# A change to a kernel

A Trainium2 kernel in Tile for eight cores. Each change is traced through the code before it is run; then its result is given, and at the end why.

## The inputs

From the reference program:

~~~python
kernel_name = 'mk_macaron_d1_jaxref_r8_b718cc'
~~~

The reference program's inputs, by name, type and shape, before any split over the cores:

~~~text
L0_attn_x: bfloat16 [8, 256, 128]
L0_attn_W_q: bfloat16 [128, 128]
L0_attn_W_k: bfloat16 [128, 128]
L0_attn_W_v: bfloat16 [128, 128]
L0_attn_W_o: bfloat16 [128, 128]
L0_ffn_gate_w: bfloat16 [8, 128]
L0_ffn_shared_gate: bfloat16 [256, 128]
L0_ffn_shared_up: bfloat16 [256, 128]
L0_ffn_shared_down: bfloat16 [128, 256]
L0_ffn_r_gate: bfloat16 [8, 256, 128]
L0_ffn_r_up: bfloat16 [8, 256, 128]
L0_ffn_r_down: bfloat16 [8, 128, 256]
~~~

## The kernel

This version passes the check below.

~~~python
import math
import numpy as np
import concourse.bass as bass
from concourse import mybir
A = mybir.AluOpType
F = mybir.ActivationFunctionType
X = mybir.AxisListType.X
BF = mybir.dt.bfloat16
F16 = mybir.dt.float16
F32 = mybir.dt.float32
U32 = mybir.dt.uint32
H = 128
NE = 8
EPS = 1e-5
SAFE = (70.0 * 8.0**0.5) ** 2
GROUPS = [list(range(8))]
ET = mybir.EngineType
def input_shard_spec():
    return {"L0_attn_x": (("core_a", "core_b", "hbm"), None, None)}
def _tables():
    import ml_dtypes
    d = np.arange(H) % 8
    freq = np.exp(-math.log(10000.0) * (2.0 * (d // 2)) / 8.0)
    col = np.arange(256)
    pos = 2 * (col % 128) + col // 128
    ang = freq[:, None] * pos[None, :]
    c = np.cos(ang)
    s = np.sin(ang) * np.where(d % 2 == 0, -1.0, 1.0)[:, None]
    sc = 8.0**-0.25
    cs = np.stack([c * sc, c * sc, s * sc, s * sc], axis=1).reshape(H, 4 * 256)
    i = np.arange(H)
    ident = np.eye(H)
    swap = np.eye(H)[i ^ 1]
    block = (i[:, None] // 8 == i[None, :] // 8).astype(np.float64)
    idt = np.concatenate([ident, swap, block], axis=1)
    jm = np.zeros((H, 4))
    for j in range(4):
        jm[:, j] = (np.arange(H) % 32) // 8 == j
    cols = np.concatenate([np.arange(H)[:, None], np.zeros((H, 1)), jm, np.full((H, 2), -0.5)], axis=1)
    idt = np.concatenate([idt, cols], axis=1)
    return idt.astype(ml_dtypes.bfloat16), cs.astype(ml_dtypes.bfloat16)
class Ctx:
    pass
def kernel(tc, ins, outs):
    nc = tc.nc
    V, S, P, T = nc.vector, nc.scalar, nc.gpsimd, nc.tensor
    out = outs[0]
    id_np, cs_np = _tables()
    id_d = nc.inline_tensor(id_np, name="mk_const_id")
    cb_d = nc.inline_tensor(cs_np, name="mk_const_cs")
    with tc.sbuf_pool(name="w", bufs=1) as wp:
        k = Ctx()
        def wt(name, shape, dt=BF):
            return wp.tile(shape, dt, name=name)
        k.x = wt("x", [128, 2, H])
        idt = wt("idt", [128, 392])
        cb = wt("cb", [128, 1024])
        cf = wt("cf", [128, 8], F32)
        gw = wt("gw", [8, H])
        sgn = wt("sgn", [128, 2, 128])
        sun = wt("sun", [128, 2, 128])
        sdn = wt("sdn", [128, 256])
        wn = wt("wn", [128, 4, 128])
        sgT = wt("sgT", [128, 1, 256])
        suT = wt("suT", [128, 1, 256])
        sdT = wt("sdT", [128, 2, 128])
        rgT = wt("rgT", [128, 1, 2048])
        ruT = wt("ruT", [128, 1, 2048])
        rdT = wt("rdT", [128, 2, 1024])
        wT = wt("wT", [128, 4, 128])
        xin = ins["L0_attn_x"][:, :, :].rearrange("b t h -> (b t) h")
        nc.sync.dma_start(out=k.x[:], in_=xin.rearrange("(p j) h -> p j h", j=2))
        def tr(t, ap):
            nc.sync.dma_start_transpose(out=t[:], in_=ap)
        nc.scalar.dma_start(out=idt[:], in_=id_d[:, :])
        P.dma_start(out=gw[:], in_=ins["L0_ffn_gate_w"][:, :])
        tr(ruT, ins["L0_ffn_r_up"][:, :, :].rearrange("e f h -> (e f) h"))
        nc.sync.dma_start(out=sgn[:], in_=ins["L0_ffn_shared_gate"][:, :].rearrange("(f p) h -> p f h", p=128))
        nc.sync.dma_start(out=sun[:], in_=ins["L0_ffn_shared_up"][:, :].rearrange("(f p) h -> p f h", p=128))
        nc.sync.dma_start(out=sdn[:], in_=ins["L0_ffn_shared_down"][:, :])
        tr(rgT, ins["L0_ffn_r_gate"][:, :, :].rearrange("e f h -> (e f) h"))
        tr(rdT, ins["L0_ffn_r_down"][:, :, :].rearrange("e h f -> (e h) f"))
        for i, w in enumerate("qkvo"):
            nc.sync.dma_start(out=wn[:, i], in_=ins["L0_attn_W_" + w][:, :])
        nc.sync.dma_start(out=cb[:], in_=cb_d[:, :])
        ident = idt[:, 0:128]
        swap = idt[:, 128:256]
        block = idt[:, 256:384]
        ctab = cb[:, 0:512].rearrange("p (a t) -> p a t", a=2)
        stab = cb[:, 512:1024].rearrange("p (a t) -> p a t", a=2)
        iotap = cf[:, 0:1]
        jmask = cf[:, 2:6]
        mh = wt("mh", [128, 2], F32)
        V.memset(mh[:], -0.5)
        mhalf = mh[:]
        wqT, wkT, wvT, woT = (wT[:, i] for i in range(4))
        junk = wt("junk", [128, 512])
        V.memset(junk[:], 0.0)
        preload = wt("preload", [128, 1], F32)
        S.activation(preload[:], junk[:, 0:1], F.Silu)
        ones = wt("ones", [128, 128])
        V.memset(ones[:], 1.0)
        vaug = wt("vaug", [128, 2, 16, 9])
        V.memset(vaug[:], 1.0)
        iota = wt("iota", [128, 1024], F16)
        P.iota(iota[:], pattern=[[1, 1024]], base=0, channel_multiplier=0, allow_small_or_imprecise_dtypes=True)
        gwT = wt("gwT", [128, 8])
        nsg = wt("nsg", [128, 8], F32)
        gwc = wt("gwc", [8, 128], F32)
        gws = wt("gws", [8, 1], F32)
        gwn = wt("gwn", [8, 2, 128])
        gwT2 = wt("gwT2", [128, 2, 8])
        wog = wt("wog", [128, 2, 8])
        wsw = wt("wsw", [128, 2, 128])
        m8b = wt("m8b", [128, 2, 8], F32)
        lgs = wt("lgs", [128, 2, 8], F32)
        ixb_ = wt("ixb_", [128, 2, 8], U32)
        def warm(dst, n, rhs=None):
            for _ in range(n):
                T.matmul(
                    dst, lhsT=junk[:, 0:128], rhs=junk[:] if rhs is None else rhs,
                    start=True, stop=True, skip_group_check=True,
                )
        def stats(sp, xt, n):
            st = sp.tile([128, 2, 6], F32, name=f"st{n}")
            mv = sp.tile([128, 2, 2], F32, name=f"mv{n}")
            rs = sp.tile([128, 2], F32, name=f"rs{n}")
            nmr = sp.tile([128, 2], F32, name=f"nmr{n}")
            ve = sp.tile([128, 2], F32, name=f"ve{n}")
            for j in range(2):
                V.bn_stats(st[:, j], xt[:, j])
            for j in range(2):
                V.bn_aggr(mv[:, j], st[:, j])
            V.tensor_scalar(ve[:], mv[:, :, 1], EPS, None, A.add)
            P.tensor_tensor(rs[:], ve[:], mhalf, A.pow)
            return mv, rs, nmr
        def normed(sp, xt, mv, rs, nmr, n):
            y = sp.tile([128, 2, H], BF, name=f"y{n}")
            V.scalar_tensor_tensor(nmr[:], mv[:, :, 0], -1.0, rs[:], A.mult, A.mult)
            for j in range(2):
                S.activation(y[:, j], xt[:, j], F.Identity, bias=nmr[:, j : j + 1], scale=rs[:, j : j + 1])
            return y
        def pick(lg, m8, ix):
            for j in range(2):
                V.max(m8[:, j], lg[:, j])
            for j in range(2):
                V.max_index(ix[:, j], m8[:, j], lg[:, j])
        def ffn(xt, n, out_dt, lgin=None):
            first = n == 1
            with tc.sbuf_pool(name=f"f{n}", bufs=1) as sp, tc.psum_pool(name=f"fp{n}", bufs=1, reuse_waits="tile") as pp:
                def ps(name, tag, shape, dt=F32):
                    bufs = {"misc": 1, "gu": 6, "acc": 1}[tag]
                    return pp.tile(shape, dt, name=f"{name}{n}", tag=tag, bufs=bufs)
                def sb(name, shape, dt=BF):
                    return sp.tile(shape, dt, name=f"{name}{n}")
                acc = ps("acc", "acc", [128, 2, 256])
                accf = acc[:].rearrange("p j t -> p (j t)")
                if first:
                    m8, ix = sb("m8", [128, 2, 8], F32), sb("ix", [128, 2, 8], U32)
                    warm(accf, 5)
                    px = ps("px", "gu", [128, 2, 128], BF)
                    xT = sb("xT", [128, 2, 128])
                    for j in range(2):
                        T.transpose(px[:, j], xt[:, j], ident)
                    S.copy(xT[:], px[:])
                    pg = ps("pg", "misc", [128, 8], BF)
                    T.transpose(pg[:], gw[:], ident[0:8, 0:8])
                    warm(accf, 1)
                else:
                    m8, ix = m8b, ixb_
                mv, rs, nmr = stats(sp, xt, n)
                if not first:
                    pick(lgin, m8, ix)
                if first:
                    V.tensor_copy(cf[:], idt[:, 384:392])
                    V.tensor_copy(gwT[:], pg[:])
                    center_gate()
                    lg = ps("lg", "gu", [128, 3, 8])
                    for j in range(2):
                        T.matmul(lg[:, j], lhsT=xT[:, j], rhs=gwT[:], start=True, stop=True)
                    T.matmul(lg[:, 2], lhsT=ones[:], rhs=gwT[:], start=True, stop=True)
                    L = sb("L", [128, 2, 8], F32)
                    V.tensor_scalar(nsg[:], lg[:, 2], -1.0, None, A.mult)
                    for j in range(2):
                        V.scalar_tensor_tensor(L[:, j], nsg[:], mv[:, j, 0:1], lg[:, j], A.mult, A.add)
                    pick(L, m8, ix)
                key = sb("key", [128, 2], F32)
                idf = sb("idf", [128, 2], F32)
                z = sb("z", [128, 2], F32)
                th = sb("th", [128, 2], F32)
                rss = sb("rss", [128, 2], F32)
                D = sb("D", [128, 2, 1024])
                def onehot(q, j):
                    c = slice(q * 512, q * 512 + 512)
                    eng = P if (q, j) == (1, 1) and not first else V
                    eng.tensor_scalar(D[:, j, c], iota[:, c], key[:, j : j + 1], None, A.is_equal)
                def gate_score():
                    V.tensor_tensor(z[:], m8[:, :, 0], rs[:], A.mult)
                    S.activation(th[:], z[:], F.Tanh, scale=0.5)
                    return normed(sp, xt, mv, rs, nmr, n)
                if first:
                    y = gate_score()
                V.tensor_scalar(key[:], ix[:, :, 0], 128.0, iotap, A.mult, A.add)
                V.tensor_copy(idf[:], ix[:, :, 0])
                onehot(0, 0)
                if not first:
                    y = gate_score()
                onehot(0, 1)
                onehot(1, 0)
                onehot(1, 1)
                V.scalar_tensor_tensor(rss[:], th[:], 1.0, rs[:], A.add, A.mult)
                ys = sb("ys", [128, 2, H])
                for j in range(2):
                    V.tensor_scalar(ys[:, j], xt[:, j], mv[:, j, 0:1], rss[:, j : j + 1], A.subtract, A.mult)
                if first:
                    warm(accf, 3)
                    p1 = ps("p1", "gu", [128, 7, 128], BF)
                    for f in range(2):
                        T.transpose(p1[:, f], sgn[:, f], ident)
                        T.transpose(p1[:, 2 + f], sun[:, f], ident)
                        T.transpose(p1[:, 4 + f], sdn[:, f * 128 : f * 128 + 128], ident)
                    S.copy(sgT[:, 0], p1[:, 0:2].rearrange("p a b -> p (a b)"))
                    S.copy(suT[:, 0], p1[:, 2:4].rearrange("p a b -> p (a b)"))
                    for i in range(2):
                        T.transpose(p1[:, 6, i * 8 : i * 8 + 8], gwn[:, i], ident[0:8, 0:8])
                    late["p1"] = p1
                warm(accf, 3, D[:, 1, 0:512])
                warm(accf, 2, D[:, 1, 512:1024])
                pT = ps("pT", "misc", [128, 2, 128], BF)
                yT = sb("yT", [128, 2, 128])
                for j in range(2):
                    T.transpose(pT[:, j], y[:, j], ident)
                S.copy(yT[:], pT[:])
                yTf = yT[:].rearrange("p j t -> p (j t)")
                xe = sb("gu", [128, NE, 2, 128])
                def gather(q):
                    for j in range(2):
                        pe = ps("pe", "gu", [128, 4, 128])
                        T.matmul(pe[:], lhsT=ys[:, j], rhs=D[:, j, q * 512 : q * 512 + 512], start=True, stop=True)
                        dst = xe[:, q * 4 : q * 4 + 4, j]
                        if j == 0:
                            S.activation(dst, pe[:], F.Copy, scale=0.5)
                        else:
                            V.tensor_scalar(dst, pe[:], 0.5, None, A.mult)
                dg = sb("dg", [128, 2, 128])
                for j in range(2):
                    V.tensor_scalar(dg[:, j], ident, idf[:, j : j + 1], None, A.mult)
                gather(0)
                gather(1)
                ixs = sb("ixs", [128, 256])
                M = sb("M", [128, NE, 256])
                ixb = ps("ixb", "misc", [128, 2, 128])
                for j in range(2):
                    T.matmul(ixb[:, j], lhsT=ones[:], rhs=dg[:, j], start=True, stop=True)
                S.copy(ixs[:], ixb[:].rearrange("p j t -> p (j t)"))
                pool_e = (6, 7)
                for e in range(NE):
                    eng = P if e in pool_e else V
                    eng.tensor_scalar(M[:, e], ixs[:], float(e), None, A.is_equal)
                gs = ps("gs", "gu", [128, 2, 256])
                us = ps("us", "gu", [128, 2, 256])
                for f in range(2):
                    T.matmul(gs[:, f], lhsT=sgT[:, 0, f * 128 : f * 128 + 128], rhs=yTf, start=True, stop=True)
                for f in range(2):
                    T.matmul(us[:, f], lhsT=suT[:, 0, f * 128 : f * 128 + 128], rhs=yTf, start=True, stop=True)
                ss = sb("ss", [128, 2, 256])
                us_ = sb("us_", [128, 2, 256])
                hs = sb("hs", [128, 2, 256])
                S.activation(ss[:], gs[:], F.Silu)
                S.copy(us_[:], us[:])
                P.tensor_tensor(hs[:], ss[:], us_[:], A.mult)
                def expand(w, f):
                    t = ps("r", "gu", [128, 256])
                    for e in range(NE):
                        c = e * 256 + f * 128
                        T.matmul(
                            t[:], lhsT=w[:, 0, c : c + 128], rhs=xe[:, e].rearrange("p j t -> p (j t)"),
                            start=(e == 0), stop=(e == NE - 1),
                        )
                    return t
                h = sb("h", [128, 2, 256])
                sg = sb("sg", [128, 2, 256])
                hm = sb("hm", [128, NE, 2, 256])
                def down(w, lh, last=False):
                    for j in range(2):
                        T.matmul(
                            acc[:, j, 0:128], lhsT=lh[:, j * 128 : j * 128 + 128], rhs=w,
                            start=down.first, stop=last, skip_group_check=True,
                        )
                        down.first = False
                down.first = True
                order = [0, 1, 6, 2, 3, 4, 7, 5]
                for f in range(2):
                    g = expand(rgT, f)
                    S.activation(sg[:, f], g[:], F.Silu)
                    if f == 0:
                        if first:
                            S.copy(sdT[:], late["p1"][:, 4:6])
                            S.copy(gwT2[:].rearrange("p a e -> p (a e)"), late["p1"][:, 6, 0:16])
                    u = expand(ruT, f)
                    if f == 1:
                        for e in order:
                            down(rdT[:, 0, e * 128 : e * 128 + 128], hm[:, e, 0])
                        for fs in range(2):
                            down(sdT[:, fs], hs[:, fs])
                    V.tensor_tensor(h[:, f], sg[:, f], u[:], A.mult)
                    for e in order:
                        eng = P if e in pool_e else V
                        eng.tensor_tensor(hm[:, e, f], h[:, f], M[:, e], A.mult)
                for e in order:
                    down(rdT[:, 1, e * 128 : e * 128 + 128], hm[:, e, 1], e == order[-1])
                if first:
                    prep_late(ps)
                xo = wt(f"xo{n}", [128, 2, H], out_dt)
                V.scalar_tensor_tensor(xo[:], acc[:, :, 0:128], 0.5, xt[:], A.mult, A.add)
            return xo
        late = {}
        def prep_late(ps):
            p2 = ps("p2", "gu", [128, 4, 128], BF)
            p3 = ps("p3", "gu", [128, 2, 128])
            for i in range(4):
                T.transpose(p2[:, i], wn[:, i], ident)
            for i in range(2):
                T.matmul(p3[:, i], lhsT=wn[:, i], rhs=swap, start=True, stop=True)
            S.activation(preload[:], ones[:, 0:1], F.Exp)
            S.copy(wT[:], p2[:])
            S.copy(wsw[:], p3[:])
        def center_gate():
            V.tensor_reduce(gws[:], gw[:], X, A.add)
            P.tensor_scalar(gws[:], gws[:], 1.0 / H, None, A.mult)
            P.tensor_tensor(gwc[:], gw[:], gws[:].broadcast_to([8, 128]), A.subtract)
            P.tensor_copy(gwn[:, 0], gwc[:])
            P.tensor_tensor(gwn[:, 1], gwc[:], gwn[:, 0], A.subtract)
        def attn(xt):
            n = 2
            with tc.sbuf_pool(name="at", bufs=1) as sp, tc.psum_pool(name="ap", bufs=1, reuse_waits="tile") as pp:
                def sb(name, shape, dt=BF):
                    return sp.tile(shape, dt, name=f"a_{name}")
                def ps(name, tag, shape, dt=F32):
                    return pp.tile(shape, dt, name=f"p_{name}", tag=tag, bufs={"s": 3, "m": 2}[tag])
                t1, t2, q, sq = (sb(nm, [128, 2, 256]) for nm in ("t1", "t2", "q", "sq"))
                km = sb("km", [128, 4, 256])
                E = sb("E", [128, 4, 4, 2, 256])
                a = sb("a", [128, 2, H])
                mv, rs, nmr = stats(sp, xt, n)
                pab = [ps(f"pab{i}", "s", [128, 2, 256]) for i in range(2)]
                junkp = ps("junk", "s", [128, 512])[:]
                pw = ps("wog", "m", [128, 8])
                pT = ps("yT", "m", [128, 2, 128], BF)
                yT = sb("yT", [128, 2, 128])
                y = sb("y", [128, 2, H])
                warm(junkp, 5)
                for i in range(2):
                    T.matmul(pw[:], lhsT=wn[:, 3], rhs=gwT2[:, i], start=(i == 0), stop=(i == 1))
                V.tensor_copy(wog[:, 0], pw[:])
                V.tensor_tensor(wog[:, 1], pw[:], wog[:, 0], A.subtract)
                for j in range(2):
                    V.tensor_scalar(y[:, j], xt[:, j], mv[:, j, 0:1], rs[:, j : j + 1], A.subtract, A.mult)
                warm(junkp, 5)
                for j in range(2):
                    T.transpose(pT[:, j], y[:, j], ident)
                V.tensor_copy(yT[:], pT[:])
                yTf = yT[:].rearrange("p j t -> p (j t)")
                for i, w in enumerate((wqT, wkT)):
                    T.matmul(pab[0][:, i], lhsT=w, rhs=yTf, start=True, stop=True)
                for i in range(2):
                    T.matmul(pab[1][:, i], lhsT=wsw[:, i], rhs=yTf, start=True, stop=True)
                pv = ps("pv", "m", [128, 2, 128])
                for j in range(2):
                    T.matmul(pv[:, j], lhsT=yT[:, j], rhs=wvT, start=True, stop=True)
                S.activation(sq[:], pab[0][:], F.Square)
                n2 = ps("n2", "m", [128, 2, 256])
                T.matmul(n2[:].rearrange("p a t -> p (a t)"), lhsT=block, rhs=sq[:].rearrange("p a t -> p (a t)"), start=True, stop=True)
                S.copy(vaug[:, :, :, 0:8], pv[:].rearrange("p j (h d) -> p j h d", d=8))
                V.tensor_tensor(t2[:], stab, pab[1][:], A.mult)
                V.tensor_tensor(t1[:], ctab, pab[0][:], A.mult)
                nm2 = sb("nm2", [128, 2], F32)
                safe = sb("safe", [128, 1], F32)
                safeb = sb("safeb", [128, 1])
                V.tensor_reduce(nm2[:], n2[:], X, A.max)
                V.tensor_tensor(q[:], t1[:], t2[:], A.add)
                V.tensor_scalar(safe[:], nm2[:, 0:1], nm2[:, 1:2], SAFE, A.mult, A.is_le)
                for j in range(4):
                    V.tensor_scalar(km[:, j], q[:, 1], jmask[:, j : j + 1], safe[:], A.mult, A.mult)
                V.tensor_copy(safeb[:], safe[:])
                o = ps("o", "m", [128, 2, 16, 9])
                begun = [True]
                def scores(j, gp):
                    st = ps("st", "s", [128, 2, 2, 256])
                    for i in range(2):
                        for gg in range(2):
                            r = 32 * (2 * gp + gg)
                            T.matmul(
                                st[:, gg, i], lhsT=km[r : r + 32, j, i * 128 : i * 128 + 128],
                                rhs=q[r : r + 32, 0], start=True, stop=True, tile_position=(r, 0),
                            )
                    if (j, gp) == (3, 1):
                        for gg in range(2):
                            S.activation(E[:, j, 2 * gp + gg], st[:, gg], F.Exp)
                    else:
                        S.activation(E[:, j, 2 * gp : 2 * gp + 2], st[:], F.Exp)
                def values(j, gp):
                    for gg in range(2):
                        g = 2 * gp + gg
                        for lt in range(2):
                            for i in range(2):
                                T.matmul(
                                    o[:, lt, 4 * g + j], lhsT=E[:, j, g, i, lt * 128 : lt * 128 + 128],
                                    rhs=vaug[:, i, 4 * g + j], start=begun[0], stop=(i == 1), skip_group_check=True,
                                )
                                begun[0] = False
                units = [(j, gp) for j in range(4) for gp in range(2)]
                for u in range(2):
                    scores(*units[u])
                hi = sb("xhi", [128, 2, 128])
                lo = sb("xlo", [128, 2, 128])
                xT = sb("xT", [128, 4, 128])
                flag = sb("flag", [1, 1], mybir.dt.int32)
                for u in range(8):
                    if u + 2 < 8:
                        scores(*units[u + 2])
                    if u == 0:
                        V.tensor_copy(hi[:], xt[:])
                        V.tensor_tensor(lo[:], xt[:], hi[:], A.subtract)
                    if u == 2:
                        pf = ps("flag", "m", [1, 1])
                        T.matmul(pf[:], lhsT=safeb[:], rhs=ones[:, 0:1], start=True, stop=True)
                        V.tensor_scalar(flag[:], pf[:], 128.0, None, A.subtract)
                    if u == 3:
                        px = ps("px", "m", [128, 4, 128], BF)
                        for j in range(2):
                            T.transpose(px[:, j], hi[:, j], ident)
                            T.transpose(px[:, 2 + j], lo[:, j], ident)
                        V.tensor_copy(xT[:], px[:])
                    values(*units[u])
                lg = ps("lg", "m", [128, 2, 8])
                lgf = [True]
                def lmm(j, lhsT, rhs, stop=False):
                    T.matmul(lg[:, j], lhsT=lhsT, rhs=rhs, start=lgf[0], stop=stop, skip_group_check=True)
                    lgf[0] = False
                for j in range(2):
                    lmm(j, xT[:, j], gwT2[:, 0])
                    lmm(j, xT[:, j], gwT2[:, 1])
                    lmm(j, xT[:, 2 + j], gwT2[:, 0])
                ri = sb("ri", [128, 2, 16], F32)
                V.reciprocal(ri[:], o[:, :, :, 8])
                V.tensor_tensor(
                    a[:].rearrange("p j (h d) -> p j h d", d=8), o[:, :, :, 0:8],
                    ri[:, :, :, None].broadcast_to([128, 2, 16, 8]), A.mult,
                )
                rv = nc.values_load(flag[:], min_val=-128, max_val=0)
                with tc.If(rv < 0):
                    exact(sb, ps, q, a)
                S.activation(preload[:], junk[:, 0:1], F.Silu)
                pT = ps("aT", "s", [128, 2, 128], BF)
                aT = sb("aT", [128, 2, 128])
                for j in range(2):
                    T.transpose(pT[:, j], a[:, j], ident)
                V.tensor_copy(aT[:], pT[:])
                po = ps("wo", "s", [128, 2, 128])
                for j in range(2):
                    T.matmul(po[:, j], lhsT=aT[:, j], rhs=woT, start=True, stop=True)
                for j in range(2):
                    lmm(j, aT[:, j], wog[:, 0])
                    lmm(j, aT[:, j], wog[:, 1], True)
                junkp = ps("warm", "s", [128, 2, 256])
                warm(junkp[:].rearrange("p a b -> p (a b)"), 6)
                xo = wt("x2", [128, 2, H], F32)
                V.tensor_tensor(xo[:], xt[:], po[:], A.add)
                S.copy(lgs[:], lg[:])
            return xo
        def exact(sb, ps, q, a):
            kh = sb("xkh", [128, 256])
            o = sb("xo", [128, 2, 16, 9], F32)
            nm = sb("xnm", [128, 1], F32)
            pr = sb("xpr", [128, 2, 128])
            prT = sb("xprT", [128, 2, 128])
            ri = sb("xri", [128, 2, 16], F32)
            with tc.For_i(0, 16) as hd:
                V.tensor_tensor(kh[:], q[:, 1], block[:, bass.ds(hd * 8, 1)].broadcast_to([128, 256]), A.mult)
                for lt in range(2):
                    st = ps("xst", "s", [128, 256])
                    T.matmul(st[:], lhsT=q[:, 0, lt * 128 : lt * 128 + 128], rhs=kh[:], start=True, stop=True)
                    V.tensor_reduce(nm[:], st[:], X, A.max, negate=True)
                    S.activation(pr[:], st[:].rearrange("p (i t) -> p i t", i=2), F.Exp, bias=nm[:])
                    pt = ps("xpt", "s", [128, 2, 128], BF)
                    for i in range(2):
                        T.transpose(pt[:, i], pr[:, i], ident)
                    V.tensor_copy(prT[:], pt[:])
                    po = ps("xpo", "s", [128, 9])
                    for i in range(2):
                        T.matmul(
                            po[:], lhsT=prT[:, i], rhs=vaug[:, i, bass.ds(hd, 1), :].rearrange("p a d -> p (a d)"),
                            start=(i == 0), stop=(i == 1),
                        )
                    V.tensor_copy(o[:, lt, bass.ds(hd, 1), :].rearrange("p a d -> p (a d)"), po[:])
            V.reciprocal(ri[:], o[:, :, :, 8])
            V.tensor_tensor(
                a[:].rearrange("p j (h d) -> p j h d", d=8), o[:, :, :, 0:8],
                ri[:, :, :, None].broadcast_to([128, 2, 16, 8]), A.mult,
            )
        with tc.manual_schedule(engines={ET.PE, ET.Activation, ET.DVE, ET.Pool}):
            x1 = ffn(k.x, 1, F32)
            x2 = attn(x1)
            x3 = ffn(x2, 3, BF, lgs)
            gate = P.nop()
        tc.hold_ready_signals(GROUPS, gate.ins)
        every = wt("every", [128, 8, 256])
        with tc.collective(replica_groups=GROUPS, shared_outs=[every[:]], sems=1) as cc:
            (recv,) = cc.sems
            cc.remote_dma_broadcast_einops(
                every[:], x3[:].rearrange("p j h -> p (j h)"), remote_sem=recv, repeat="R p f -> S p R f"
            )
            cc.wait_inc(recv, 16, acquire=[every[:]])
        nc.sync.dma_start(out=out[:, :, :].rearrange("r (p j) h -> p r (j h)", j=2), in_=every[:])
~~~

## The check

Each version is built for the chip and then run in the instruction-level simulator with its race detector on. The run must end, and the outputs must be finite and agree with the reference within bounds. A version can fail by a data race, a semaphore race, a deadlock, NaN or inf, wrong values, a read of memory that it has not written, or a refusal by the build. The simulator fills memory that was never written with NaN and refuses most reads of bytes that still belong to an earlier tile. Tile gives a tile its slot at its first write; tiles of one tag take their slots in the order in which the code first writes them, while other ready work may be reordered; a deadlock over slots is found when the kernel is built.

## Change 1, to the kernel above

~~~diff
--- before.py
+++ after.py
@@ -12,6 +12,8 @@
 H = 128
 NE = 8
 EPS = 1e-5
+CAP = 64
+NS = NE * CAP
 SAFE = (70.0 * 8.0**0.5) ** 2
 GROUPS = [list(range(8))]
 ET = mybir.EngineType
@@ -29,33 +31,34 @@
     sc = 8.0**-0.25
     cs = np.stack([c * sc, c * sc, s * sc, s * sc], axis=1).reshape(H, 4 * 256)
     i = np.arange(H)
-    ident = np.eye(H)
+    jm = np.stack([i % 32 // 8 == j for j in range(4)], axis=1)
+    slots = np.tile(CAP * np.arange(NE), (H, 2))
+    experts = np.tile(np.arange(NE), (H, 1))
+    id1 = np.concatenate([np.eye(H), jm, experts, slots], axis=1)
     swap = np.eye(H)[i ^ 1]
-    block = (i[:, None] // 8 == i[None, :] // 8).astype(np.float64)
-    idt = np.concatenate([ident, swap, block], axis=1)
-    jm = np.zeros((H, 4))
-    for j in range(4):
-        jm[:, j] = (np.arange(H) % 32) // 8 == j
-    cols = np.concatenate([np.arange(H)[:, None], np.zeros((H, 1)), jm, np.full((H, 2), -0.5)], axis=1)
-    idt = np.concatenate([idt, cols], axis=1)
-    return idt.astype(ml_dtypes.bfloat16), cs.astype(ml_dtypes.bfloat16)
+    block = i[:, None] // 8 == i[None, :] // 8
+    before = i[:, None] < i[None, :]
+    id2 = np.concatenate([before, block, swap], axis=1)
+    return [t.astype(ml_dtypes.bfloat16) for t in (id1, id2, cs)]
 class Ctx:
     pass
 def kernel(tc, ins, outs):
     nc = tc.nc
     V, S, P, T = nc.vector, nc.scalar, nc.gpsimd, nc.tensor
     out = outs[0]
-    id_np, cs_np = _tables()
-    id_d = nc.inline_tensor(id_np, name="mk_const_id")
+    id1_np, id2_np, cs_np = _tables()
+    id1_d = nc.inline_tensor(id1_np, name="mk_const_id1")
+    id2_d = nc.inline_tensor(id2_np, name="mk_const_id2")
     cb_d = nc.inline_tensor(cs_np, name="mk_const_cs")
     with tc.sbuf_pool(name="w", bufs=1) as wp:
         k = Ctx()
         def wt(name, shape, dt=BF):
             return wp.tile(shape, dt, name=name)
         k.x = wt("x", [128, 2, H])
-        idt = wt("idt", [128, 392])
+        id1 = wt("id1", [128, 156])
+        id2 = wt("id2", [128, 384])
         cb = wt("cb", [128, 1024])
-        cf = wt("cf", [128, 8], F32)
+        cf = wt("cf", [128, 12], F32)
         gw = wt("gw", [8, H])
         sgn = wt("sgn", [128, 2, 128])
         sun = wt("sun", [128, 2, 128])
@@ -72,24 +75,27 @@
         nc.sync.dma_start(out=k.x[:], in_=xin.rearrange("(p j) h -> p j h", j=2))
         def tr(t, ap):
             nc.sync.dma_start_transpose(out=t[:], in_=ap)
-        nc.scalar.dma_start(out=idt[:], in_=id_d[:, :])
+        nc.scalar.dma_start(out=id1[:], in_=id1_d[:, :])
+        nc.sync.dma_start(out=id2[:], in_=id2_d[:, :])
         P.dma_start(out=gw[:], in_=ins["L0_ffn_gate_w"][:, :])
-        tr(ruT, ins["L0_ffn_r_up"][:, :, :].rearrange("e f h -> (e f) h"))
         nc.sync.dma_start(out=sgn[:], in_=ins["L0_ffn_shared_gate"][:, :].rearrange("(f p) h -> p f h", p=128))
         nc.sync.dma_start(out=sun[:], in_=ins["L0_ffn_shared_up"][:, :].rearrange("(f p) h -> p f h", p=128))
         nc.sync.dma_start(out=sdn[:], in_=ins["L0_ffn_shared_down"][:, :])
+        tr(ruT, ins["L0_ffn_r_up"][:, :, :].rearrange("e f h -> (e f) h"))
         tr(rgT, ins["L0_ffn_r_gate"][:, :, :].rearrange("e f h -> (e f) h"))
         tr(rdT, ins["L0_ffn_r_down"][:, :, :].rearrange("e h f -> (e h) f"))
         for i, w in enumerate("qkvo"):
             nc.sync.dma_start(out=wn[:, i], in_=ins["L0_attn_W_" + w][:, :])
         nc.sync.dma_start(out=cb[:], in_=cb_d[:, :])
-        ident = idt[:, 0:128]
-        swap = idt[:, 128:256]
-        block = idt[:, 256:384]
+        ident = id1[:, 0:128]
+        slot0 = id1[:, 140:156]
+        before = id2[:, 0:128]
+        block = id2[:, 128:256]
+        swap = id2[:, 256:384]
         ctab = cb[:, 0:512].rearrange("p (a t) -> p a t", a=2)
         stab = cb[:, 512:1024].rearrange("p (a t) -> p a t", a=2)
-        iotap = cf[:, 0:1]
-        jmask = cf[:, 2:6]
+        jmask = cf[:, 0:4]
+        experts = cf[:, 4:12]
         mh = wt("mh", [128, 2], F32)
         V.memset(mh[:], -0.5)
         mhalf = mh[:]
@@ -102,8 +108,8 @@
         V.memset(ones[:], 1.0)
         vaug = wt("vaug", [128, 2, 16, 9])
         V.memset(vaug[:], 1.0)
-        iota = wt("iota", [128, 1024], F16)
-        P.iota(iota[:], pattern=[[1, 1024]], base=0, channel_multiplier=0, allow_small_or_imprecise_dtypes=True)
+        iota = wt("iota", [128, NS], F16)
+        P.iota(iota[:], pattern=[[1, NS]], base=0, channel_multiplier=0, allow_small_or_imprecise_dtypes=True)
         gwT = wt("gwT", [128, 8])
         nsg = wt("nsg", [128, 8], F32)
         gwc = wt("gwc", [8, 128], F32)
@@ -172,7 +178,7 @@
                 if not first:
                     pick(lgin, m8, ix)
                 if first:
-                    V.tensor_copy(cf[:], idt[:, 384:392])
+                    V.tensor_copy(cf[:], id1[:, 128:140])
                     V.tensor_copy(gwT[:], pg[:])
                     center_gate()
                     lg = ps("lg", "gu", [128, 3, 8])
@@ -184,79 +190,67 @@
                     for j in range(2):
                         V.scalar_tensor_tensor(L[:, j], nsg[:], mv[:, j, 0:1], lg[:, j], A.mult, A.add)
                     pick(L, m8, ix)
-                key = sb("key", [128, 2], F32)
-                idf = sb("idf", [128, 2], F32)
+                oh = sb("oh", [128, 2, 8])
+                sel = sb("sel", [128, 2, 8], F32)
+                slot = sb("slot", [128, 2], F32)
+                over = sb("over", [128, 1], F32)
+                flag = sb("flag", [1, 1], mybir.dt.int32)
                 z = sb("z", [128, 2], F32)
                 th = sb("th", [128, 2], F32)
                 rss = sb("rss", [128, 2], F32)
-                D = sb("D", [128, 2, 1024])
-                def onehot(q, j):
-                    c = slice(q * 512, q * 512 + 512)
-                    eng = P if (q, j) == (1, 1) and not first else V
-                    eng.tensor_scalar(D[:, j, c], iota[:, c], key[:, j : j + 1], None, A.is_equal)
-                def gate_score():
-                    V.tensor_tensor(z[:], m8[:, :, 0], rs[:], A.mult)
-                    S.activation(th[:], z[:], F.Tanh, scale=0.5)
-                    return normed(sp, xt, mv, rs, nmr, n)
+                D = sb("D", [128, 2, NS])
+                ys = sb("ys", [128, 2, H])
+                V.tensor_tensor(
+                    oh[:], experts[:, None, :].broadcast_to([128, 2, 8]), ix[:, :, 0:1].broadcast_to([128, 2, 8]), A.is_equal
+                )
+                pos = ps("pos", "misc", [128, 3, 8])
+                ohf = oh[:].rearrange("p j e -> p (j e)")
+                posf = pos[:, 0:2].rearrange("p j e -> p (j e)")
+                T.matmul(posf, lhsT=ident, rhs=slot0, start=True, stop=False, skip_group_check=True)
+                T.matmul(posf, lhsT=before, rhs=ohf, start=False, stop=False, skip_group_check=True)
+                T.matmul(pos[:, 1], lhsT=ones[:], rhs=oh[:, 0], start=False, stop=True, skip_group_check=True)
+                for j in range(2):
+                    T.matmul(pos[:, 2], lhsT=ones[:], rhs=oh[:, j], start=False, stop=(j == 1), skip_group_check=True)
+                V.tensor_tensor(z[:], m8[:, :, 0], rs[:], A.mult)
+                S.activation(th[:], z[:], F.Tanh, scale=0.5)
+                y = normed(sp, xt, mv, rs, nmr, n)
+                V.tensor_tensor(sel[:], oh[:], pos[:, 0:2], A.mult)
+                V.tensor_reduce(slot[:], sel[:], X, A.add)
+                V.tensor_reduce(over[:], pos[:, 2], X, A.max)
+                for j in range(2):
+                    V.tensor_scalar(D[:, j], iota[:], slot[:, j : j + 1], None, A.is_equal)
+                V.scalar_tensor_tensor(rss[:], th[:], 1.0, rs[:], A.add, A.mult)
+                for j in range(2):
+                    V.tensor_scalar(ys[:, j], xt[:, j], mv[:, j, 0:1], rss[:, j : j + 1], A.subtract, A.mult)
+                V.tensor_scalar(flag[:], over[0:1], float(CAP), None, A.subtract)
                 if first:
-                    y = gate_score()
-                V.tensor_scalar(key[:], ix[:, :, 0], 128.0, iotap, A.mult, A.add)
-                V.tensor_copy(idf[:], ix[:, :, 0])
-                onehot(0, 0)
-                if not first:
-                    y = gate_score()
-                onehot(0, 1)
-                onehot(1, 0)
-                onehot(1, 1)
-                V.scalar_tensor_tensor(rss[:], th[:], 1.0, rs[:], A.add, A.mult)
-                ys = sb("ys", [128, 2, H])
-                for j in range(2):
-                    V.tensor_scalar(ys[:, j], xt[:, j], mv[:, j, 0:1], rss[:, j : j + 1], A.subtract, A.mult)
-                if first:
-                    warm(accf, 3)
                     p1 = ps("p1", "gu", [128, 7, 128], BF)
                     for f in range(2):
                         T.transpose(p1[:, f], sgn[:, f], ident)
                         T.transpose(p1[:, 2 + f], sun[:, f], ident)
                         T.transpose(p1[:, 4 + f], sdn[:, f * 128 : f * 128 + 128], ident)
+                    for i in range(2):
+                        T.transpose(p1[:, 6, i * 8 : i * 8 + 8], gwn[:, i], ident[0:8, 0:8])
                     S.copy(sgT[:, 0], p1[:, 0:2].rearrange("p a b -> p (a b)"))
                     S.copy(suT[:, 0], p1[:, 2:4].rearrange("p a b -> p (a b)"))
-                    for i in range(2):
-                        T.transpose(p1[:, 6, i * 8 : i * 8 + 8], gwn[:, i], ident[0:8, 0:8])
-                    late["p1"] = p1
-                warm(accf, 3, D[:, 1, 0:512])
-                warm(accf, 2, D[:, 1, 512:1024])
+                warm(accf, 2, D[:, 0])
                 pT = ps("pT", "misc", [128, 2, 128], BF)
                 yT = sb("yT", [128, 2, 128])
                 for j in range(2):
                     T.transpose(pT[:, j], y[:, j], ident)
                 S.copy(yT[:], pT[:])
                 yTf = yT[:].rearrange("p j t -> p (j t)")
-                xe = sb("gu", [128, NE, 2, 128])
-                def gather(q):
+                xe = sb("xe", [128, NS])
+                hf = NS // 2
+                for q in range(2):
+                    pe = ps("pe", "gu", [128, hf])
+                    c = slice(q * hf, q * hf + hf)
                     for j in range(2):
-                        pe = ps("pe", "gu", [128, 4, 128])
-                        T.matmul(pe[:], lhsT=ys[:, j], rhs=D[:, j, q * 512 : q * 512 + 512], start=True, stop=True)
-                        dst = xe[:, q * 4 : q * 4 + 4, j]
-                        if j == 0:
-                            S.activation(dst, pe[:], F.Copy, scale=0.5)
-                        else:
-                            V.tensor_scalar(dst, pe[:], 0.5, None, A.mult)
-                dg = sb("dg", [128, 2, 128])
-                for j in range(2):
-                    V.tensor_scalar(dg[:, j], ident, idf[:, j : j + 1], None, A.mult)
-                gather(0)
-                gather(1)
-                ixs = sb("ixs", [128, 256])
-                M = sb("M", [128, NE, 256])
-                ixb = ps("ixb", "misc", [128, 2, 128])
-                for j in range(2):
-                    T.matmul(ixb[:, j], lhsT=ones[:], rhs=dg[:, j], start=True, stop=True)
-                S.copy(ixs[:], ixb[:].rearrange("p j t -> p (j t)"))
-                pool_e = (6, 7)
-                for e in range(NE):
-                    eng = P if e in pool_e else V
-                    eng.tensor_scalar(M[:, e], ixs[:], float(e), None, A.is_equal)
+                        T.matmul(pe[:], lhsT=ys[:, j], rhs=D[:, j, c], start=(j == 0), stop=(j == 1))
+                    if q == 0:
+                        S.activation(xe[:, c], pe[:], F.Copy, scale=0.5)
+                    else:
+                        V.tensor_scalar(xe[:, c], pe[:], 0.5, None, A.mult)
                 gs = ps("gs", "gu", [128, 2, 256])
                 us = ps("us", "gu", [128, 2, 256])
                 for f in range(2):
@@ -266,54 +260,110 @@
                 ss = sb("ss", [128, 2, 256])
                 us_ = sb("us_", [128, 2, 256])
                 hs = sb("hs", [128, 2, 256])
+                h = sb("h", [128, 2, NS])
+                sg = sb("sg", [128, 2, NS])
+                Dt = sb("Dt", [128, 2, 4, 128])
+                ob = sb("ob", [128, 4, 128])
                 S.activation(ss[:], gs[:], F.Silu)
-                S.copy(us_[:], us[:])
-                P.tensor_tensor(hs[:], ss[:], us_[:], A.mult)
                 def expand(w, f):
-                    t = ps("r", "gu", [128, 256])
+                    t = ps("r", "gu", [128, NS])
                     for e in range(NE):
                         c = e * 256 + f * 128
                         T.matmul(
-                            t[:], lhsT=w[:, 0, c : c + 128], rhs=xe[:, e].rearrange("p j t -> p (j t)"),
-                            start=(e == 0), stop=(e == NE - 1),
+                            t[:, e * CAP : e * CAP + CAP], lhsT=w[:, 0, c : c + 128], rhs=xe[:, e * CAP : e * CAP + CAP],
+                            start=True, stop=True,
                         )
                     return t
-                h = sb("h", [128, 2, 256])
-                sg = sb("sg", [128, 2, 256])
-                hm = sb("hm", [128, NE, 2, 256])
-                def down(w, lh, last=False):
-                    for j in range(2):
-                        T.matmul(
-                            acc[:, j, 0:128], lhsT=lh[:, j * 128 : j * 128 + 128], rhs=w,
-                            start=down.first, stop=last, skip_group_check=True,
-                        )
-                        down.first = False
-                down.first = True
-                order = [0, 1, 6, 2, 3, 4, 7, 5]
+                us2 = []
                 for f in range(2):
                     g = expand(rgT, f)
                     S.activation(sg[:, f], g[:], F.Silu)
-                    if f == 0:
-                        if first:
-                            S.copy(sdT[:], late["p1"][:, 4:6])
-                            S.copy(gwT2[:].rearrange("p a e -> p (a e)"), late["p1"][:, 6, 0:16])
-                    u = expand(ruT, f)
-                    if f == 1:
-                        for e in order:
-                            down(rdT[:, 0, e * 128 : e * 128 + 128], hm[:, e, 0])
-                        for fs in range(2):
-                            down(sdT[:, fs], hs[:, fs])
-                    V.tensor_tensor(h[:, f], sg[:, f], u[:], A.mult)
-                    for e in order:
-                        eng = P if e in pool_e else V
-                        eng.tensor_tensor(hm[:, e, f], h[:, f], M[:, e], A.mult)
-                for e in order:
-                    down(rdT[:, 1, e * 128 : e * 128 + 128], hm[:, e, 1], e == order[-1])
+                    us2.append(expand(ruT, f))
+                S.copy(us_[:], us[:])
+                P.tensor_tensor(hs[:], ss[:], us_[:], A.mult)
+                V.tensor_tensor(h[:, 0], sg[:, 0], us2[0][:], A.mult)
+                for q in range(2):
+                    c = slice(q * hf, q * hf + hf)
+                    V.tensor_tensor(h[:, 1, c], sg[:, 1, c], us2[1][:, c], A.mult)
+                dT = ps("dT", "misc", [128, 2, 4, 128], BF)
+                for j in range(2):
+                    for r in range(4):
+                        T.transpose(dT[:, j, r], D[:, j, r * 128 : r * 128 + 128], ident)
+                if first:
+                    S.copy(sdT[:], p1[:, 4:6])
+                    S.copy(gwT2[:].rearrange("p a e -> p (a e)"), p1[:, 6, 0:16])
+                S.copy(Dt[:, 0], dT[:, 0])
+                V.tensor_copy(Dt[:, 1], dT[:, 1])
+                o = [ps(f"o{q}", "gu", [128, 2, 128]) for q in range(2)]
+                def down(q, f):
+                    for e in range(4 * q, 4 * q + 4):
+                        b = (e % 2) * CAP
+                        T.matmul(
+                            o[q][b : b + CAP, (e // 2) % 2], lhsT=h[:, f, e * CAP : e * CAP + CAP],
+                            rhs=rdT[:, f, e * 128 : e * 128 + 128], start=(f == 0 and e % 4 < 2), stop=(f == 1),
+                            tile_position=(0, b), skip_group_check=True,
+                        )
+                for q in range(2):
+                    down(q, 0)
+                rv = nc.values_load(flag[:], min_val=-CAP, max_val=256 - CAP)
+                with tc.If(rv > 0):
+                    routed_exact(sb, ps, xt, ix, ys, Dt)
+                for fs in range(2):
+                    for j in range(2):
+                        T.matmul(
+                            acc[:, j, 0:128], lhsT=hs[:, fs, j * 128 : j * 128 + 128], rhs=sdT[:, fs],
+                            start=(fs == 0 and j == 0), stop=False, skip_group_check=True,
+                        )
+                for q in range(2):
+                    down(q, 1)
+                S.copy(ob[:, 0:2], o[0][:])
+                V.tensor_copy(ob[:, 2:4], o[1][:])
+                for r in range(4):
+                    for j in range(2):
+                        T.matmul(
+                            acc[:, j, 0:128], lhsT=Dt[:, j, r], rhs=ob[:, r], start=False, stop=(r == 3), skip_group_check=True,
+                        )
                 if first:
                     prep_late(ps)
                 xo = wt(f"xo{n}", [128, 2, H], out_dt)
                 V.scalar_tensor_tensor(xo[:], acc[:, :, 0:128], 0.5, xt[:], A.mult, A.add)
             return xo
+        def routed_exact(sb, ps, xt, ix, ys, Dt):
+            idf = sb("idf", [128, 2], F32)
+            dg = sb("dg", [128, 2, 128])
+            ixs = sb("ixs", [128, 256])
+            yst = sb("yst", [128, 256])
+            M = sb("M", [128, 256])
+            xm = sb("xm", [128, 256])
+            sg = sb("sgx", [128, 256])
+            h = sb("hx", [128, 2, 256])
+            V.memset(Dt[:], 0.0)
+            V.tensor_copy(idf[:], ix[:, :, 0])
+            pt = ps("xt", "gu", [128, 2, 128], BF)
+            pi = ps("xi", "gu", [128, 2, 128])
+            gu = ps("xg", "gu", [128, 2, 256])
+            for j in range(2):
+                V.tensor_scalar(dg[:, j], ident, idf[:, j : j + 1], None, A.mult)
+                T.transpose(pt[:, j], ys[:, j], ident)
+                T.matmul(pi[:, j], lhsT=ones[:], rhs=dg[:, j], start=True, stop=True)
+            V.tensor_scalar(yst[:], pt[:].rearrange("p j t -> p (j t)"), 0.5, None, A.mult)
+            V.tensor_copy(ixs[:], pi[:].rearrange("p j t -> p (j t)"))
+            with tc.For_i(0, NE) as e:
+                V.tensor_scalar(M[:], ixs[:], experts[:, bass.ds(e, 1)], None, A.is_equal)
+                V.tensor_tensor(xm[:], yst[:], M[:], A.mult)
+                for f in range(2):
+                    c = bass.ds(e * 256 + f * 128, 128)
+                    T.matmul(gu[:, 0], lhsT=rgT[:, 0, c], rhs=xm[:], start=True, stop=True)
+                    T.matmul(gu[:, 1], lhsT=ruT[:, 0, c], rhs=xm[:], start=True, stop=True)
+                    S.activation(sg[:], gu[:, 0], F.Silu)
+                    V.tensor_tensor(h[:, f], sg[:], gu[:, 1], A.mult)
+                for j in range(2):
+                    for f in range(2):
+                        T.matmul(
+                            pi[:, j], lhsT=h[:, f, j * 128 : j * 128 + 128], rhs=rdT[:, f, bass.ds(e * 128, 128)],
+                            start=(f == 0), stop=(f == 1),
+                        )
+                    V.scalar_tensor_tensor(xt[:, j], pi[:, j], 0.5, xt[:, j], A.mult, A.add)
         late = {}
         def prep_late(ps):
             p2 = ps("p2", "gu", [128, 4, 128], BF)
@@ -356,7 +406,7 @@
                 V.tensor_tensor(wog[:, 1], pw[:], wog[:, 0], A.subtract)
                 for j in range(2):
                     V.tensor_scalar(y[:, j], xt[:, j], mv[:, j, 0:1], rs[:, j : j + 1], A.subtract, A.mult)
-                warm(junkp, 5)
+                warm(junkp, 3)
                 for j in range(2):
                     T.transpose(pT[:, j], y[:, j], ident)
                 V.tensor_copy(yT[:], pT[:])
~~~

### Trace

1. The hunks in order:
   - Constants: `CAP=64`, `NS=512`. `idt` is split into `id1` [128,156] and `id2` [128,384]; `cf` grows to 12 columns.
   - DMAs: `id2` is loaded on sync, and the `ruT` transpose moves behind `sgn`, `sun` and `sdn`.
   - Views: `slot0`, `before`, `block`, `swap`, `jmask`, `experts`. `iota` shrinks to 512.
   - Routing: `oh`, `pos` (tag `misc`), `sel`, `slot`, `over`, `flag`; `D` becomes [128,2,512].
   - Gather into `xe` [128,512]. `expand` works per 64 slots, `dT` (`misc`) feeds `Dt`, `o[0..1]` (`gu`) feed `ob`, and `acc` is rebuilt.
   - A new `tc.If` calls `routed_exact`. `attn` has two fewer warm matmuls.

2. Tables. `id1` is 128+4+8+16 = 156 columns: identity 0:128, `jm` 128:132, experts 132:140, slots 140:156. `cf` copies `id1[:, 128:140]`, so `cf[:, 0:4]` is `jm` and `cf[:, 4:12]` is experts. `slot0 = id1[:, 140:156]` holds 0, 64, ..., 448 twice, all exact in bf16. `id2` order is before, block, swap, matching the three slices. Nothing still reads `iotap` or `idt`. `V.tensor_copy(cf[:], ...)` precedes `oh` on pass 1, and `cf` persists to pass 3.

3. Is `oh` legal? `experts` is F32 and `ix` is U32, both in SBUF from partition 0. VectorE computes in FP32 and converts integers, and 0..7 are exact. The output is bf16 0/1, stepping over [128,2,8] on every operand.

4. Are the sums in `pos` sound? The first matmul, with `start=True`, clears the bank bits and writes columns 0..15 with `slot0`. `before` with `lhsT[k,m] = k<m` adds the count of earlier tokens in each half. `pos[:, 1]` then adds the whole of half 0. `pos[:, 2]` has clear bits, so j=0 overwrites and j=1 adds, giving totals. The Trainium skill's PSUM page describes this idiom: one `first_mm` per bank, then disjoint columns overwrite on clear bits. Columns 0..7 never get `stop=True`; that page gives `last_mm` no observable effect on trn2, and these calls carry `skip_group_check=True`.

5. Slot numbers: a token of expert 3 in half 1, with 20 in half 0 and 5 earlier, gets 192+25 = 217. `sel` keeps only that column and the reduce returns it in F32. `iota` reaches 511, exact in F16. `D[:, j]` therefore has one 1 per token, and no two tokens share a slot while every count is at most 64. `over` is the largest count, so `flag = over-64` lies in -32..192, inside the `values_load` bounds -64..192.

6. Gather: q=0 covers slots 0..255, q=1 covers 256..511. `start=(j == 0), stop=(j == 1)` sums both halves into `pe`, then `xe[:, c]` takes 0.5 times it. Empty slots get 0 from the matmul, so no byte of `xe` is unwritten.

7. `expand`: e=0 writes columns 0:64, e=3 192:256, e=7 448:512, the tile being 2048 bytes, one bank. Each has `start=True` in the same bank: does that spoil earlier slices? Only bits are cleared, not data, and no slice accumulates twice.

8. `down`: for q=0, e=0 goes to partitions 0:64, block 0, with start; e=1 to 64:128, block 0, with start; e=2 to 0:64, block 1, no start; e=3 to 64:128, block 1. The two starts cover different quadrants, and block 1 finds clear bits and overwrites. f=1 adds everywhere. K=128 rows with M=64 at `tile_position=(0, b)` agrees with the output's start partition. For q=1, e=7 gives b=64, block 1, which becomes `ob[:, 3]`, slots 448..511: consistent with `Dt[:, j, r]` at r=3.

9. `acc`: the shared matmuls start at fs=0, j=0; j=1 finds its bits cleared by that start; fs=1 adds; the eight routed matmuls add. `warm(accf, 2, D[:, 0])` precedes that start and leaves no residue. `ob` is finite and `Dt` fully written by the S and V copies. Those two copies read one bank from two engines; same-bank pairs of two engines within a tile are serialized by the dependency tracker.

10. Slots, `misc` (one): pg, pos, pT, dT. pos waits for V's `gwT` copy; pT for V's `sel` and `over`, whose inputs are the pos matmuls ahead of pT on PE; dT for S's `yT` copy. On S, `sgT` and `suT` precede `yT`, and their transposes precede pT on PE. No cycle.

11. Slots, `gu` (six), up to the `If`: px, lg, p1, pe, pe, gs, us, then four `r`, then o0, o1. p1 now lives until `S.copy(gwT2[:].rearrange("p a e -> p (a e)"), p1[:, 6, 0:16])`, and us until `S.copy(us_[:], us[:])`, both after all expands. At the fourth `r`, held for long are p1, us, u0 plus g1 and u1: five. g0 and g1 are freed by Silu, which waits only on its own matmuls. At o0 and o1: p1, us, u0, u1, o0, o1 at most, exactly six, all earlier ones released without needing o. Within the `If`: o0, o1, xt, xi, xg, five. gu 6 + misc 1 + acc 1 is 8 banks.

12. In the passing code p1 stays live past `us` while six further `gu` tiles are taken, so slots come from whatever is free; a fixed rotation would already have stalled there. Step 11 stands.

13. `gwn` transposes now precede S's `sgT` copy: PE waits for Pool's `center_gate`, which waits only for `gw` and V's reduce. No wait returns to PE beyond `pg`, already issued.

14. `routed_exact`: `Dt` is zeroed, so the compact result contributes zero, and `xt` takes 0.5 times each expert's output. Masked columns give silu(0)·0 = 0. `gu`, `M`, `xm`, `sg` and `h` are written before read on each trip, and `ixs` is copied before `pi` is reused. Is `experts[:, bass.ds(e, 1)]` accepted as a pointer scalar at a register offset? The attention fallback uses `bass.ds` on tensor operands and a matmul rhs, not on a scalar; the Trainium skill does not say. This remains open and also concerns the build.

15. Would the branch be taken? Mean load is 32 of 256, so over 64 is unlikely for drawn floats; if taken, the arithmetic above still agrees with the reference, in bf16 for pass 1.

16. Pool's `hs` still follows `us_`, which is now copied after all expands; all its operands are in SBUF. `D`, `Dt` and `xe` are smaller than the removed `D`, `M` and `hm`, so space shrinks.

17. Weighing: no certain fault was found. The riskiest new access is the split accumulation in `o[q]` across the `If`, closed by `start=(f == 0 and e % 4 < 2)` with private banks. The residual risk is a builder refusal of the dynamic scalar of step 14. The forecast is a pass.

Verdict before the run: it passes the check (chance of passing: 77 in 100).

### Result

The version passed the check.

## Why change 1 passed

A near version deadlocked:

~~~text
concourse.bass_interp.DeadlockException: Deadlock detected!
Tile xt1_370 (needed by I-359, BassTileConditionalBlock from kernel.py::309) is waiting for a slot of tag 'gu' of pool 'fp1' (bufs=6); only 2 of that tag's slots are held (by o01_335, o11_336), but this control-flow block can't start until as many are free as its body uses.
If the tiles on a line above must be live at the same time, raise bufs= for their tag or give some of them another tag.
Core 0, ins I-414, InstMatmult from kernel.py::313 deadlocked waiting for instruction I-359, BassTileConditionalBlock from kernel.py::309 to start in instruction I-414
[cut]
~~~

From that version to this one:

~~~diff
--- before.py
+++ after.py
@@ -342,4 +342,5 @@
             pt = ps("xt", "gu", [128, 2, 128], BF)
             pi = ps("xi", "gu", [128, 2, 128])
+            gu = ps("xg", "gu", [128, 2, 256])
             for j in range(2):
                 V.tensor_scalar(dg[:, j], ident, idf[:, j : j + 1], None, A.mult)
@@ -352,19 +353,16 @@
                 V.tensor_tensor(xm[:], yst[:], M[:], A.mult)
                 for f in range(2):
-                    g = ps("xg", "gu", [128, 256])
-                    u = ps("xu", "gu", [128, 256])
                     c = bass.ds(e * 256 + f * 128, 128)
-                    T.matmul(g[:], lhsT=rgT[:, 0, c], rhs=xm[:], start=True, stop=True)
-                    T.matmul(u[:], lhsT=ruT[:, 0, c], rhs=xm[:], start=True, stop=True)
-                    S.activation(sg[:], g[:], F.Silu)
-                    V.tensor_tensor(h[:, f], sg[:], u[:], A.mult)
-                for j in range(2):
-                    po = ps("xp", "gu", [128, 128])
+                    T.matmul(gu[:, 0], lhsT=rgT[:, 0, c], rhs=xm[:], start=True, stop=True)
+                    T.matmul(gu[:, 1], lhsT=ruT[:, 0, c], rhs=xm[:], start=True, stop=True)
+                    S.activation(sg[:], gu[:, 0], F.Silu)
+                    V.tensor_tensor(h[:, f], sg[:], gu[:, 1], A.mult)
+                for j in range(2):
                     for f in range(2):
                         T.matmul(
-                            po[:], lhsT=h[:, f, j * 128 : j * 128 + 128], rhs=rdT[:, f, bass.ds(e * 128, 128)],
+                            pi[:, j], lhsT=h[:, f, j * 128 : j * 128 + 128], rhs=rdT[:, f, bass.ds(e * 128, 128)],
                             start=(f == 0), stop=(f == 1),
                         )
-                    V.scalar_tensor_tensor(xt[:, j], po[:], 0.5, xt[:, j], A.mult, A.add)
+                    V.scalar_tensor_tensor(xt[:, j], pi[:, j], 0.5, xt[:, j], A.mult, A.add)
         late = {}
         def prep_late(ps):
~~~

The change could most easily have broken at the slots of tag `gu` around `with tc.If(rv > 0)`. `down(q, 0)` opens `o[0]` and `o[1]` before the block; `down(q, 1)` and the copies into `ob` come after it, so both slots stay held across it. The pool gives `"gu": 6`, so four are free.

The deciding rule comes from the message: the block "can't start until as many are free as its body uses". This version's body makes three `gu` tiles, `xt`, `xi` and `xg`: `gu = ps("xg", "gu", [128, 2, 256])` carries gate and up together, and the expert output reuses `pi[:, j]`. Two held plus three is five of six.

The near version's body named five, `xt`, `xi`, `xg`, `xu` and `xp`, in eight calls (`xg` and `xu` twice, `xp` twice). How the tool counts them is not printed, but both figures exceed four. The message reports two slots held, by `o01_335` and `o11_336`, and I-414, likely the shared-expert matmul into `acc` just after the block, waiting for I-359. The `o` slots are freed only after that matmul in program order, so the cycle closes. That deadlock was found while building and left no program.

On a chip. No chip run of this version is shown, and a pass in the simulator leaves that open.

The trace in hindsight. The forecast was right. Step 11 decided it: "o0, o1, xt, xi, xg, five" recounts correctly against six slots. It did not state the rule that a block needs all its slots before it starts, which here leads to the same count.



Step 15 rests on a guess about the load, since the drawn inputs are not printed. Step 14's doubt over `experts[:, bass.ds(e, 1)]` is settled for the build only; whether any run entered `routed_exact` is not shown, so its arithmetic counts as not run. Step 17 names `o[q]` accumulation as the riskiest access, while the near version broke on slots.

To carry over. When a conditional block is placed between the first write and the last read of tiles of a pool tag that its body does not use, add the slots these hold across it to every tile of that tag its body uses, loops included, and compare with `bufs`.
